# A change to a kernel

A Trainium2 kernel in Tile. Each change is traced through the code before it is run; then its result is given, and at the end why.

## The inputs

From the reference program:

~~~python
kernel_name = 'mk_adj_preln_d4_adj_64_76e23d'
~~~

The reference program's inputs, by name, type and shape:

~~~text
x: float32 [16, 1024, 64]
adj: float32 [16, 1024, 1024]
nodemask: bool [16, 1024]
L0_gnn_t: float32 []
L0_gnn_W1: float32 [128, 64]
L0_gnn_b1: float32 [64]
L0_gnn_W2: float32 [64, 64]
L0_gnn_b2: float32 [64]
L0_gnn_E1: float32 [128, 64]
L0_gnn_be1: float32 [64]
L0_gnn_E2: float32 [64, 1]
L0_gnn_be2: float32 [1]
L2_gnn_W1: float32 [64, 128]
L2_gnn_b1: float32 [128]
L2_gnn_W2: float32 [128, 64]
L2_gnn_b2: float32 [64]
L3_gnn_W_neighbors: float32 [64, 64]
L3_gnn_W_self: float32 [64, 64]
L3_gnn_bias: float32 [1, 64]
~~~

## The kernel

This version passes the check below. Parts that the changes do not touch are left out, as marked.

~~~python
from contextlib import ExitStack
import concourse.bass as bass
import concourse.tile as tile
from concourse import mybir
from concourse._compat import with_exitstack
F32 = mybir.dt.float32
F16 = mybir.dt.float16
BF = mybir.dt.bfloat16
I32 = mybir.dt.int32
U16 = mybir.dt.uint16
U8 = mybir.dt.uint8
AF = mybir.ActivationFunctionType
ALU = mybir.AluOpType
AX = mybir.AxisListType
P = 128
C = 64
NB = 8
N = 1024
G = 32
L = 32
NCG = 16
NK = 6
NP = 4
T_THRESH = 10.0
F_ID, F_SW, F_ROW, F_LIDX, F_SGN, F_S2, F_RK, F_END = 0, 128, 380, 385, 386, 387, 403, 915
B_SW, B_SW2, B_LB, B_END = 0, 252, 504, 3576
H_ID, H_OFF, H_ONE, H_G, H_PI, H_END = 0, 128, 256, 384, 516, 1028
I16 = mybir.dt.int16
GROUPS = [
# ... lines 30 to 35 left out
BIG = 1e30
E_ID, E_ONE, E_CAP, E_LOW, E_CN, E_HALF, E_Q, E_END = 0, 128, 256, 264, 272, 280, 288, 352
J_ID, J_BIG, J_OFF, J_ST, J_ROW, J_ONE, J_PI, J_NI, J_NEG, J_END = 0, 128, 256, 384, 896, 1920, 2048, 2176, 2184, 2312
PLACES = [21, 19, 17, 16, 15, 13, 12, 11]
PACKS, NPACK = [(0, 0, 21, 2, 64), (1, 0, 23, 1, 32), (1, 32, 24, 4, 24), (2, 0, 28, 10, 12)], 3
LISTS = [40, 24, 24, 16, 16, 16, 16, 16]
FIRST = [0, 40, 64, 112, 144, 176]
KB = 4
def _wanted(cap, low):
    places = set()
    for m in range(low, cap + 1):
        above = (cap + 1) // 2 - (m + 1) // 2
        places |= {above + k * (m - 1) // 4 for k in (1, 2, 3)} | {above - k * (1 - m) // 4 for k in (1, 2, 3)}
    return sorted(places)
def _network(cap, low, above):
    n = 1
    while n < cap:
# ... lines 53 to 64 left out
    live, kept = set(_wanted(cap, low)), []
# ... lines 66 to 73 left out
def _patterns(items):
# ... lines 75 to 93 left out
    return out
def _program(cap, low, above, homes):
    home, out = [0] * cap, []
    for layer, flips in zip(_network(cap, low, above), homes.split(), strict=True):
        pairs = sorted({(home[i], home[j]) for i, j, _, _ in layer})
        steps, moved = ([], []), []
        for (s, u), flip in zip(pairs, flips, strict=True):
            some = [c for c in layer if (home[c[0]], home[c[1]]) == (s, u)]
            for greater in (True, False):
                moves = flip in ("bi" if greater else "bj")
                to = (s if greater else u) ^ moves
                for first, dims in _patterns([(i, j) for i, j, a, b in some if (a if greater else b)]):
                    steps[0 if moves else 1].append((greater, s, u, to, first, dims))
                moved += [c[0 if greater else 1] for c in some if moves]
        for e in moved:
            home[e] ^= 1
        out += steps[0] + steps[1]
    return out, [(home[q], q, e) for e, q in enumerate(_wanted(cap, low))]
QT = sum(len(_wanted(cap, low)) * n for _, n, cap, low, *_ in GROUPS)
@with_exitstack
def general_path(ctx: ExitStack, tc: tile.TileContext, t: dict, out: bass.AP):
    nc = tc.nc
    x_in, adj, nodemask = t["x"], t["adj"], t["nodemask"]
    B = x_in.shape[0]
    const = ctx.enter_context(tc.tile_pool(name="const", bufs=1))
    loads = ctx.enter_context(tc.tile_pool(name="loads", bufs=3))
    graph = ctx.enter_context(tc.tile_pool(name="graph", bufs=1))
    nodes = ctx.enter_context(tc.tile_pool(name="nodes", bufs=2))
    srt = ctx.enter_context(tc.tile_pool(name="srt", bufs=2))
    wpool = ctx.enter_context(tc.tile_pool(name="wpool", bufs=2))
    work = ctx.enter_context(tc.tile_pool(name="work", bufs=2))
    rows = ctx.enter_context(tc.tile_pool(name="rows", bufs=1))
    psum = ctx.enter_context(tc.tile_pool(name="psum", bufs=1, space=bass.MemoryType.PSUM))
    dram = ctx.enter_context(tc.tile_pool(name="dram", bufs=2, space=bass.MemoryType.DRAM))
    def bank(dt=F32):
        return psum.tile([P, 2048 // mybir.dt.size(dt)], dt, tag="t", name="pt", bufs=2)
    def big(shape, dt):
        return work.tile(shape, dt, tag="big", name="big", bufs=4)
    def mid(shape, dt):
        return work.tile(shape, dt, tag="mid", name="mid", bufs=4)
    cf = const.tile([P, F_END], F32, name="cf")
    nc.sync.dma_start(cf, t["cf"])
    cb = const.tile([P, B_END], BF, name="cb")
    nc.scalar.dma_start(cb, t["cb"])
    ch = const.tile([P, H_END], F16, name="ch")
    nc.scalar.dma_start(ch, t["ch"])
    identf, identh = cf[:, F_ID:F_ID + P], ch[:, H_ID:H_ID + P]
# ... lines 141 to 147 left out
    def swin(table, o):
        return table[:, 124 - o:252 - o]
    sw_f, sw_b, sw_b256 = cf[:, F_SW:F_SW + 252], cb[:, B_SW:B_SW + 252], cb[:, B_SW2:B_SW2 + 252]
    eps = const.tile([P, 1], F32, name="eps")
    nc.vector.memset(eps, 1e-5)
    def weight(name, n):
        w = const.tile([n, t[name].shape[1]], F32, name=name)
        nc.gpsimd.dma_start(w, t[name])
        return w
    def column(name, n):
        w = const.tile([n, 1], F32, name=name)
        nc.gpsimd.dma_start(w, t[name].rearrange("(n o) -> n o", o=1))
        return w
    def along(name, src):
        w = const.tile([P, C], F32, name=name)
        nc.gpsimd.dma_start(w, bass.AP(tensor=src.tensor, offset=src.offset, ap=[[0, P], [1, C]]))
        return w[:, None, :].to_broadcast([P, NB, C])
# ... lines 165 to 170 left out
    mask8 = const.tile([B * NB, P], U8, name="mask8")
    nc.gpsimd.dma_start(mask8, nodemask.rearrange("b (i p) -> (b i) p", p=P))
    maskf = const.tile([B * NB, P], F32, name="maskf")
# ... lines 174 to 176 left out
    mask = const.tile([P, B, NB], F32, name="mask")
    nc.vector.tensor_copy(mask.rearrange("p b i -> p (b i)"), pm[:, :B * NB])
    def preln(x):
        ha = nodes.tile([P, NB, C + 1], F32, name="ha")
        s = nodes.tile([P, 4, NB], F32, name="stat")
# ... lines 182 to 194 left out
    def transposed(h, dst):
        for q in range(2):
            p = bank()
            for u in range(4):
                nc.tensor.transpose(p[:C, u * P:(u + 1) * P], h[:, 4 * q + u, :C], identf)
            nc.scalar.copy(dst[:, q * 512:(q + 1) * 512], p[:C, :])
    def messages(h, adjt, dst, p0):
        for q in range(2):
            p = bank()
            for j in range(NB):
                nc.tensor.matmul(p[p0:p0 + C, :], h[:, j, :C], adjt[:, j, q * 512:(q + 1) * 512],
                                 start=j == 0, stop=j == NB - 1)
            nc.scalar.copy(dst[:, q * 512:(q + 1) * 512], p[p0:p0 + C, :])
    def per_node(p, lhs, w):
        for i in range(NB):
            nc.tensor.matmul(p[:, i * C:(i + 1) * C], lhs[:, i * P:(i + 1) * P], w, start=True, stop=True)
        return p.rearrange("p (i c) -> p i c", c=C)
    def load_graph(b):
        adjt = graph.tile([P, NB, N], F32, name="adjt")
        validt = graph.tile([P, NB, N], F16, name="validt")
        rems = [work.tile([P, NB // 2, N], U8, tag="cd", name="rem") for _ in range(2)]
        for i in range(NB):
            a = loads.tile([P, N], F32, name="a")
# ... lines 218 to 232 left out
            si = nodes.tile([P, 2], I32, name="si")
            nc.vector.tensor_scalar(si[:, 0:1], cum[:, N - 1:N], 1.0, None, op0=ALU.add)
            nc.vector.tensor_scalar(si[:, 1:2], si[:, 0:1], 1, None, op0=ALU.arith_shift_right)
            sf = nodes.tile([P, 4], F32, name="sf")
# ... lines 237 to 255 left out
        deg = graph.tile([P, 3, NB], F32, name="deg")
# ... lines 257 to 264 left out
        ha = preln(x)
# ... lines 266 to 276 left out
    def layer1(x, adjt):
        ha = preln(x)
        den = nodes.tile([P, NB], F32, name="den")
# ... lines 280 to 299 left out
    def network(key, pay):
        def exchange(a, b, lo, hi, pa, pb, plo, phi, shape):
# ... lines 302 to 306 left out
            m = srt.tile([P, 512], F16, name="sm", bufs=1)
            d = srt.tile([P, 512], F16, name="sd", bufs=1)
# ... lines 309 to 317 left out
        def fresh():
            return (srt.tile([P, 512], F32, name="sk"),
                    None if pay is None else srt.tile([P, 512], F16, name="sp"))
        def step(size, mirror):
            nonlocal key, pay
            h = size // 2
            k2, p2 = fresh()
            def halves(v):
                if v is None:
                    return None, None
                v = v.rearrange("p (u v) -> p u v", v=size)
                return v[:, :, :h], (v[:, :, size - 1:h - 1:-1] if mirror else v[:, :, h:])
            (a, b), (lo, hi), (pa, pb), (plo, phi) = map(halves, (key, k2, pay, p2))
            exchange(a, b, lo, hi, pa, pb, plo, phi, (512 // size, h))
            key, pay = k2, p2
# ... lines 333 to 357 left out
    def rank_nodes(ha):
        key = srt.tile([P, 512], F32, name="sk")
# ... lines 360 to 374 left out
        scratch = dram.tile([G, C, L], F32, name="scratch")
# ... lines 376 to 378 left out
        split = srt.tile([P, 3, NCG, L], BF, name="split", bufs=1)
# ... lines 380 to 383 left out
        key = srt.tile([P, 512], F32, name="sk")
# ... lines 385 to 399 left out
        buk = srt.tile([P, NB, NCG, 4], F16, name="buk", bufs=1)
        bits = srt.tile([P, NP, NB, NCG, 4], F16, name="bits", bufs=1)
# ... lines 402 to 412 left out
    def positions(validt):
        kb = rows.tile([P, NK, N], F16, name="kb")
        kr = rows.tile([P, 512], F16, name="kr")
        coef = rows.tile([P, 512], F32, name="coef")
# ... lines 417 to 436 left out
    def bucket_weights(cg, buk, bits):
        bk = buk[:, :, cg, None, :]
        oh = wpool.tile([P, NB, G + 1, 4], BF, name="oh")
        nc.vector.tensor_tensor(oh, bk.to_broadcast([P, NB, G + 1, 4]),
                                iota_g[:, None].to_broadcast([P, NB, G + 1, 4]), ALU.is_equal)
        below = wpool.tile([P, NB, G, 4], BF, name="below")
        nc.vector.tensor_tensor(below, bk.to_broadcast([P, NB, G, 4]),
                                iota_g[:, None, 1:].to_broadcast([P, NB, G, 4]), ALU.is_lt)
        edge = wpool.tile([P, NB, G, 4], BF, name="edge", bufs=1)
        nc.vector.tensor_tensor(edge, oh[:, :, 1:], oh[:, :, :G], ALU.subtract)
        pieces = [wpool.tile([P, NB, G, 4], BF, name="piece", bufs=5) for _ in range(NP)]
# ... lines 448 to 452 left out
    def ts(o, a, s0, op0, s1=None, op1=None):
        if op1 is None:
            nc.vector.tensor_scalar(o, a, s0, None, op0=op0)
        else:
            nc.vector.tensor_scalar(o, a, s0, s1, op0=op0, op1=op1)
    SHR, AND = ALU.logical_shift_right, ALU.bitwise_and
    def bit_counts(w):
        c1, c2, c4, u = (rows.tile([P, 512], U16, name=n) for n in ("c1", "c2", "c4", "tmp"))
        tt = nc.vector.tensor_tensor
        ts(u, w, 1, SHR, 0x5555, AND)
        tt(c1, w, u, ALU.subtract)
        ts(u, c1, 2, SHR, 0x3333, AND)
        ts(c2, c1, 0x3333, AND)
        tt(c2, c2, u, ALU.add)
        ts(u, c2, 4, SHR)
        tt(c4, c2, u, ALU.add)
        ts(c4, c4, 0x0F0F, AND)
        return c1, c2, c4, u
    def select_bit(w0, w1, r):
        tt = nc.vector.tensor_tensor
        m, s, v = (rows.tile([P, 512], U16, name=n) for n in ("m", "s", "v"))
        def descend(n, first=False):
            tt(m, r, v, ALU.is_ge)
            tt(v, v, m, ALU.mult)
            tt(r, r, v, ALU.subtract)
            if first:
                ts(s, m, float(n), ALU.mult)
            else:
                ts(v, m, float(n), ALU.mult)
                tt(s, s, v, ALU.add)
# ... lines 483 to 489 left out
        top = rows.tile([P, 512], U16, name="top")
# ... lines 491 to 499 left out
        place = rows.tile([P, 512], BF, name="place", bufs=2)
        tt(place, s, top, ALU.add)
        return place
    def quantiles(ha, validt, split, buk, bits, kb, kr, coef):
        res = nodes.tile([P, NB, C], F32, name="res", bufs=1)
        for cgp in range(NCG // 2):
            acc = [psum.tile([P, 512], F32, name=n) for n in ("cu", "h0", "h1")]
            below_k = []
            for tl in range(4):
# ... lines 509 to 511 left out
                cd = work.tile([P, 2 + NP, 512], F16, name="cd")
                for i, w in enumerate(weights):
                    p = psum.tile([P, 512], F32, name="pg", bufs=2)
# ... lines 515 to 522 left out
                for k in range(NK):
                    pr = work.tile([P, 1 + NP, 512], BF, name="pr")
# ... lines 525 to 532 left out
            w0, w1, r = (rows.tile([P, 512], U16, name=n) for n in ("w0", "w1", "r"))
# ... lines 534 to 537 left out
            val = psum.tile([P, 512], F32, name="val")
            for tl in range(4):
                g, h = divmod(tl, 2)
                cg = 2 * cgp + g
                if h == 0:
                    tab = work.tile([P, 3, L, 4], BF, name="tab")
# ... lines 544 to 567 left out
            def part(v, h):
                v = v[:, 4 * h:4 * h + 4, :C].rearrange("p f (c g) -> p f g c", g=NCG)
                return v[:, :, 2 * cgp:2 * cgp + 2, :]
# ... lines 571 to 574 left out
        ha = preln(x)
        split, buk, bits = rank_nodes(ha)
        res = quantiles(ha, validt, split, buk, bits, *positions(validt))
        rt = big([P, N], F32)
# ... lines 579 to 590 left out
        ha = preln(x)
# ... lines 592 to 602 left out
    for b in range(B):
        x = nodes.tile([P, NB, C], F32, name="x")
        nc.gpsimd.dma_start(x, x_in[b].rearrange("(i p) c -> p i c", p=P))
        adjt, validt, inv_deg = load_graph(b)
        layer0(x, adjt)
        layer1(x, adjt)
        layer2(b, x, validt)
        layer3(x, adjt, inv_deg)
        nc.gpsimd.dma_start(out[b].rearrange("(i p) c -> p i c", p=P), x)
@with_exitstack
def direct_path(ctx: ExitStack, tc: tile.TileContext, t: dict, out: bass.AP, flag):
    nc = tc.nc
    x_in, adj, nodemask = t["x"], t["adj"], t["nodemask"]
    B = x_in.shape[0]
    const = ctx.enter_context(tc.tile_pool(name="const", bufs=1))
    loads = ctx.enter_context(tc.tile_pool(name="loads", bufs=2))
    graph = ctx.enter_context(tc.tile_pool(name="graph", bufs=1))
    nodes = ctx.enter_context(tc.tile_pool(name="nodes", bufs=2))
    lists = ctx.enter_context(tc.tile_pool(name="lists", bufs=2))
    work = ctx.enter_context(tc.tile_pool(name="work", bufs=2))
    raws = ctx.enter_context(tc.tile_pool(name="raws", bufs=1))
    psum = ctx.enter_context(tc.tile_pool(name="psum", bufs=1, space=bass.MemoryType.PSUM))
    dram = ctx.enter_context(tc.tile_pool(name="dram", bufs=2, space=bass.MemoryType.DRAM))
    tt, ts, act = nc.vector.tensor_tensor, nc.vector.tensor_scalar, nc.scalar.activation
    cf = const.tile([P, E_END], F32, name="ef")
    nc.sync.dma_start(cf, t["ef"])
    ch = const.tile([P, J_END], F16, name="eh")
    nc.scalar.dma_start(ch, t["eh"])
    identf, onesf = cf[:, E_ID:E_ID + P], cf[:, E_ONE:E_ONE + P]
    cap8, low8, cn8, half8 = (cf[:, e:e + NB] for e in (E_CAP, E_LOW, E_CN, E_HALF))
    identh, big_i, offdiag, minus_i = (ch[:, e:e + P] for e in (J_ID, J_BIG, J_OFF, J_NEG))
    stair, pidx = ch[:, J_ST:J_ST + N // 2], ch[:, J_PI:J_PI + P]
    nid = ch[:, J_NI:J_NI + NB]
    jrow, onerow = ch[0:1, J_ROW:J_ROW + N], ch[0:1, J_ONE:J_ONE + P]
    cols = const.tile([P, 8], F32, name="cols")
    eps, none, wcol = cols[:, :1], cols[:, 1:3], cols[:, 3:6]
    nc.vector.memset(eps, 1e-5)
    bad = const.tile([P, NB], F32, name="bad")
    nc.vector.memset(bad, 0.0)
    over_all = const.tile([P, NB], F32, name="over_all")
    nc.vector.memset(over_all, 0.0)
    def weight(name, n):
        w = const.tile([n, t[name].shape[1]], F32, name=name)
        nc.gpsimd.dma_start(w, t[name])
        return w
    def column(name, n, twice=1):
        w = const.tile([twice * n, 1], F32, name=name)
        for u in range(twice):
            nc.gpsimd.dma_start(w[u * n:(u + 1) * n], t[name].rearrange("(n o) -> n o", o=1))
        return w
    def both_halves(name, apart=0):
        w = const.tile([P, t[name].shape[1] + apart], F32, name=name)
        if apart:
            nc.vector.memset(w, 0.0)
        for u in range(2):
            nc.gpsimd.dma_start(w[u * C:(u + 1) * C, u * apart:u * apart + t[name].shape[1]], t[name])
        return w
    def row(name, src):
        w = const.tile([1, C], F32, name=name)
        nc.gpsimd.dma_start(w, bass.AP(tensor=src.tensor, offset=src.offset, ap=[[C, 1], [1, C]]))
        return w[:, None, :].to_broadcast([1, NB, C])
    w01, w02 = weight("L0_gnn_W1", 2 * C), both_halves("L0_gnn_W2", C)
    b01, b02 = column("L0_gnn_b1", C, 2), row("b02", t["L0_gnn_b2"])
    w21, w22 = both_halves("L2_gnn_W1"), weight("L2_gnn_W2", P)
    b21, b22 = column("L2_gnn_b1", P), row("b22", t["L2_gnn_b2"])
    w3n, w3s = both_halves("L3_gnn_W_neighbors", C), both_halves("L3_gnn_W_self", C)
    b3 = row("b3", t["L3_gnn_bias"])
    mask8 = lists.tile([B * NB, P], U8, tag="nbt", name="mask8")
    nc.gpsimd.dma_start(mask8, nodemask.rearrange("b (i p) -> (b i) p", p=P))
    maskf = lists.tile([B * NB, P], F32, tag="ab", name="maskf")
    nc.vector.tensor_copy(maskf, mask8)
    pm = psum.tile([P, 512], F32, tag="t", name="pt", bufs=3)
    nc.tensor.transpose(pm[:, :B * NB], maskf, identf[:B * NB, :B * NB])
    mask = const.tile([P, B, NB], F32, name="mask")
    nc.vector.tensor_copy(mask.rearrange("p b i -> p (b i)"), pm[:, :B * NB])
    class Clock:
        dve = pe = act = pool = 0.0
    clk = Clock()
    def after(dve=0.0, pe=0.0, act=0.0, lat=0.3):
        clk.dve += dve
        at = clk.dve
        if pe:
            clk.pe = at = max(clk.pe, at) + pe
        if act:
            clk.act = at = max(clk.act, at) + act
        return at + lat
    def bank(dt=F32):
        return psum.tile([P, 2048 // mybir.dt.size(dt)], dt, tag="t", name="pt", bufs=3)
    def bank2():
        return psum.tile([P, N], F32, tag="t2", name="pt2", bufs=2)
    def big(u, shape):
        return work.tile(shape, F32, tag=f"big{u}", name="big", bufs=1)
    def mid(u, shape):
        return work.tile(shape, F32, tag=f"mid{u}", name="mid", bufs=2)
    def preln(u, x, ha):
        s = nodes.tile([P, 4, NB], F32, name="stat")
# ... lines 699 to 703 left out
        act(sq, xc, AF.Square)
        yield after(1.5, act=0.65, lat=1.2)
        nc.vector.tensor_reduce(s[:, 2], sq, AX.X, ALU.add)
        act(s[:, 3], s[:, 2], AF.Sqrt, bias=eps, scale=1.0 / C)
        yield after(0.7, act=1.0, lat=1.5)
        nc.vector.reciprocal(s[:, 2], s[:, 3])
        tt(xc, xc, s[:, 2, :, None].to_broadcast([P, NB, C]), ALU.mult)
        act(ha[:, :, :C], xc, AF.Relu)
        yield after(0.9, act=0.65)
    def transposed(h, dst):
        for q in range(2):
            p = bank()
            for u in range(4):
                nc.tensor.transpose(p[:C, u * P:(u + 1) * P], h[:, 4 * q + u, :C], identf)
            nc.scalar.copy(dst[:, q * 512:(q + 1) * 512], p[:C, :])
        clk.pe = max(clk.pe, clk.dve) + 3
        clk.act = max(clk.act, clk.pe) + 1.2
    def messages(h, adjt, dst, p0, n=C):
        p = bank2()
        for j in range(NB):
            for q in range(2):
                s = slice(q * 512, (q + 1) * 512)
                nc.tensor.matmul(p[p0:p0 + n, s], h[:, j, :n], adjt[:, j, s], start=j == 0, stop=j == NB - 1)
        nc.scalar.copy(dst, p[p0:p0 + n, :])
    def paired(hs, dst):
        p = bank()
        for q in range(4):
            for e, h in enumerate(hs):
                nc.tensor.matmul(p[:, q * P:(q + 1) * P], h[:, 2 * q:2 * q + 2, :].rearrange("p u c -> p (u c)"), identf,
                                 start=e == 0, stop=e == len(hs) - 1)
        nc.scalar.copy(dst, p)
        clk.pe = max(clk.pe, clk.dve) + 2.0 * len(hs)
        clk.act = max(clk.act, clk.pe) + 0.7
    def per_node(p, lhs, w, n, bias=None, x=None):
        o = NB // n * C
        v = p.rearrange("p (i c) -> p i c", c=C)
        if bias is not None:
            nc.tensor.matmul(v, onesf[:1], bias, start=True, stop=False)
        if x is not None:
            nc.tensor.matmul(v, identf, x, start=False, stop=False)
        for i in range(n):
            nc.tensor.matmul(p[:, i * o:(i + 1) * o], lhs[:, i * P:(i + 1) * P], w, start=bias is None,
                             stop=bias is None or i == n - 1)
        return v
    def even(v, u):
        return v.rearrange("c (q u p) -> c u q p", u=2, p=P)[:, u]
    marks = []
    slots = const.tile([1, 8], F32, name="mark")
    opened = const.tile([1, 2], F32, name="gate")
    def gate():
        if not marks or clk.dve > marks[-1] + 3.0:
            k = len(marks)
            nc.vector.memset(slots[:, k % 8:k % 8 + 1], 0.0)
            clk.dve += 0.15
            nc.gpsimd.tensor_copy(opened[:, k % 2:k % 2 + 1], slots[:, k % 8:k % 8 + 1])
            marks.append(clk.dve)
    state = [dict() for _ in range(B)]
    done = set()
    queued = []
    def load_rows(k):
        if k < B * NB // 2:
            a = loads.tile([P, 2, N], F32, name="a", bufs=2)
            nc.sync.dma_start(a, adj[k // 4, k % 4 * 2 * P:(k % 4 + 1) * 2 * P, :].rearrange("(u p) n -> p u n", p=P))
            queued.extend((a[:, 0], a[:, 1]))
    def adjacency(b):
        g = state[b]
        adjt = graph.tile([P, NB, N], F32, name="adjt")
        nb = graph.tile([P, NB, N], F16, name="nb")
        mn = nodes.tile([P, 3, NB], F32, name="mn")
# ... lines 773 to 790 left out
        g.update(adjt=adjt, at=clk.act)
        done.add(("rows", b))
        si = nodes.tile([P, 2, NB], I32, name="si")
        sf = nodes.tile([P, 4, NB], F32, name="sf")
# ... lines 795 to 804 left out
        gone = graph.tile([P, NB, N], F16, name="gone")
        signs = nodes.tile([P, NB], F32, name="signs", bufs=1)
        def flipped(i):
            nbt = lists.tile([P, NB, P], F16, name="nbt")
            act(nbt, adjt[:, :, i * P:(i + 1) * P], AF.Sign, accum_out=signs[:, i:i + 1])
            return nbt
        nbt = flipped(0)
        waiting = None
        for i in range(NB):
            following = flipped(i + 1) if i + 1 < NB else None
            p = bank2()
            for j in range(NB):
# ... lines 817 to 819 left out
                if j == i:
                    nc.tensor.matmul(p[:, o:e], minus_i, stair[:, :e - o], start=False, stop=j % 4 == 3)
            for q in range(2):
                s = slice(q * 512, (q + 1) * 512)
                act(gone[:, i, s], p[:, s], AF.Abs, bias=sf[:, 2 + q, i:i + 1], scale=2.0)
            nbt = following
            ready = after(0, pe=3.7, act=2.4, lat=3.0)
            if waiting:
                yield waiting[1]
                ts(gone[:, waiting[0], :], gone[:, waiting[0], :], sf[:, 1, waiting[0]:waiting[0] + 1], -1.0,
                   op0=ALU.is_equal, op1=ALU.mult)
                clk.dve += 0.5
            waiting = (i, ready)
        yield waiting[1]
        ts(gone[:, waiting[0], :], gone[:, waiting[0], :], sf[:, 1, waiting[0]:waiting[0] + 1], -1.0,
           op0=ALU.is_equal, op1=ALU.mult)
        clk.dve += 0.5
        tt(signs, signs, mn[:, 2], ALU.subtract)
        tt(over_all, over_all, signs, ALU.add)
        keys_d = dram.tile([N, N], F16, name="keys_d")
        ms = nodes.tile([P, NB], F32, name="ms")
        for i in range(NB):
            p = bank2()
            for q in range(2):
                s = slice(q * 512, (q + 1) * 512)
                nc.tensor.matmul(p[:, s], big_i, nb[:, i, s], start=True, stop=False)
                nc.tensor.matmul(p[:, s], big_i, gone[:, i, s], start=False, stop=False)
                nc.tensor.matmul(p[:, s], onerow, jrow[:, s], start=False, stop=False)
                for j in range(4 * q, 4 * q + 4):
                    d = slice(j * P, (j + 1) * P)
                    nc.tensor.matmul(p[:, d], gone[:, j, i * P:(i + 1) * P], big_i, start=False,
                                     stop=j == 4 * q + 3 and i // 4 != q)
                if i // 4 == q:
                    nc.tensor.matmul(p[:, i * P:(i + 1) * P], identh, big_i, start=False, stop=True)
            if b:
                act(nb[:, i, :], p, AF.Relu)
            else:
                ts(nb[:, i, :], p, 0.0, None, op0=ALU.max)
            if i % 2:
                nc.sync.dma_start(keys_d[(i - 1) * P:(i + 1) * P].rearrange("(u p) n -> p u n", p=P), nb[:, i - 1:i + 1])
            act(p, p, AF.Sign, accum_out=ms[:, i:i + 1])
            yield after(0, pe=4.5, act=2.3) - 4.0
        mv = nodes.tile([P, NB], F32, name="mv", bufs=1)
        act(mv, ms, AF.Copy, bias=512.0, scale=0.5)
        yield clk.act + 2.0
        key = nodes.tile([P, NB], F32, name="key", bufs=1)
        nc.vector.scalar_tensor_tensor(key, ms, 512.0, cn8, op0=ALU.mult, op1=ALU.add)
        neg = nodes.tile([P, NB], F32, name="neg", bufs=1)
        ts(neg, key, -1.0, None, op0=ALU.mult)
        p = bank2()
        for q in range(2):
            spread = lists.tile([P, 4, P], F32, tag="ab", name="spread")
            tt(spread, identf[:, None, :].to_broadcast([P, 4, P]),
               key[:, 4 * q:4 * q + 4, None].to_broadcast([P, 4, P]), ALU.mult)
            nc.tensor.matmul(p[:, q * 512:(q + 1) * 512], onesf, spread.rearrange("p j m -> p (j m)"),
                             start=True, stop=True)
        over = nodes.tile([P, NB], F32, name="over", bufs=1)
        for i in range(NB):
            sink = lists.tile([P, N], F16, tag="ab", name="sink")
            act(sink, p, AF.Sign, bias=neg[:, i:i + 1], accum_out=over[:, i:i + 1])
        yield after(1.6, pe=1.3, act=10.5, lat=2.0)
        pos = nodes.tile([P, NB], I32, name="pos", bufs=5)
        ts(pos, over, 0.5, 511.5, op0=ALU.mult, op1=ALU.add)
        pi = nodes.tile([P, 2, NB], I32, name="pi", bufs=1)
        ts(pi[:, 0], pos, P - 1, None, op0=ALU.bitwise_and)
        ts(pi[:, 1], pos, 7, None, op0=ALU.arith_shift_right)
        ph = nodes.tile([P, 2, NB], F16, name="ph", bufs=1)
        nc.vector.tensor_copy(ph, pi)
        low = lists.tile([P, NB, P], F16, tag="ab", name="low")
        tt(low, pidx[:, None, :].to_broadcast([P, NB, P]), ph[:, 0, :, None].to_broadcast([P, NB, P]), ALU.is_equal)
        high = nodes.tile([P, NB, NB], F16, name="high", bufs=1)
        tt(high, pidx[:, None, :NB].to_broadcast([P, NB, NB]), ph[:, 1, :, None].to_broadcast([P, NB, NB]),
           ALU.is_equal)
        both = nodes.tile([P, 2, NB, NB], F16, name="both", bufs=1)
        tt(both[:, 0], high, nid[:, :, None].to_broadcast([P, NB, NB]), ALU.mult)
        tt(both[:, 1], high, mv[:, :, None].to_broadcast([P, NB, NB]), ALU.mult)
        p = bank()
        for i in range(NB):
            nc.tensor.matmul(p[:, :2 * NB].rearrange("p (s k) -> p s k", k=NB), low[:, i, :], both[:, :, i, :],
                             start=i == 0, stop=i == NB - 1)
        m = nodes.tile([P, NB], F32, name="m", bufs=3)
        nc.scalar.copy(m, p[:, NB:2 * NB])
        yield after(2.3, pe=1.2, act=0.2) + 1.5
        node = nodes.tile([P, NB], I32, name="node", bufs=3)
        nc.vector.tensor_copy(node, p[:, :NB])
        clk.dve += 0.1
        g.update(pos=pos, node=node, m=m, keys_d=keys_d)
        done.add(("keys", b))
    def neighbour_lists(b):
        g = state[b]
        ks = []
        def load_keys(i):
            if i < NB:
                k = lists.tile([P, N], F16, name="k", bufs=KB)
                nc.gpsimd.indirect_dma_start(k, None, g["keys_d"],
                                             bass.IndirectOffsetOnAxis(ap=g["node"][:, i:i + 1], axis=0))
                clk.pool = max(clk.pool, clk.dve) + 1.3
                ks.append((k, clk.pool + 3.5))
        gate()
        for i in range(KB):
            load_keys(i)
        index = lists.tile([P, FIRST[-1]], I32, name="index")
        pack_d = dram.tile([NPACK, P], I32, name="pack_d")
        pack = nodes.tile([P, NPACK], I32, name="pack")
        g.update(index=index, pack=pack)
        m = g["m"]
        for i in range(NB):
# ... lines 927 to 930 left out
            yield at
            nc.vector.max(out=eights[0], in_=src)
            clk.dve += 1.15
            yield clk.dve
            less, before = src.bitcast(I16), None
            for r in range(1, LISTS[i] // 8):
# ... lines 937 to 942 left out
                most = nodes.tile([P, 8], U16, name="most")
                nc.vector.max(out=most, in_=less.bitcast(U16))
                ts(eights[r], most.bitcast(I16), 0.0, least, op0=ALU.min, op1=ALU.add)
                clk.dve += 1.8
                yield clk.dve
            load_keys(i + KB)
            if i + 1 == GROUPS[k][0] + n:
                e, z = FIRST[k], FIRST[k + 1]
                to, of = (v[:, e:z].rearrange("p (s u i) -> p u s i", u=2, i=n) for v in (index, found))
                less = nodes.tile([P, 32], F32, name="less", bufs=1)[:, :(z - e) // 2]
                less = less.rearrange("p (s i) -> p s i", i=n)
                ts(less, of[:, 0], 0.0, float(N + 1), op0=ALU.is_equal, op1=ALU.mult)
                nc.vector.tensor_copy(to[:, 1], of[:, 1])
                tt(to[:, 0], less, of[:, 0], ALU.add)
# ... lines 957 to 964 left out
        s = nodes.tile([P, 2, NB], F32, name="s")
# ... lines 966 to 969 left out
        above = nodes.tile([P, 2, NB], I32, name="above")
# ... lines 971 to 974 left out
        at = nodes.tile([P, 3, NB], F32, name="at")
        for k in range(3):
            nc.vector.scalar_tensor_tensor(at[:, k], s[:, 1], (k + 1) / 4, s[:, 0], op0=ALU.mult, op1=ALU.add)
        far = lists.tile([P, 3, QT], F32, name="far", bufs=1)
# ... lines 979 to 988 left out
        yield after(1.7, act=1.7)
        while b >= 2 and ("sorts", b - 2) not in done:
            yield None
        wts = lists.tile([P, QT], F32, name="wts", bufs=2)
# ... lines 993 to 995 left out
        g.update(wts=wts)
        done.add(("lists", b))
    def layers(b):
        g = state[b]
        adjt = g["adjt"]
        x = nodes.tile([P, NB, C], F32, name="x", bufs=3)
        nc.sync.dma_start(x, x_in[b].rearrange("(i p) c -> p i c", p=P))
        yield max(g["at"], clk.dve + 3)
        ha = nodes.tile([P, NB, C + 1], F32, name="ha")
# ... lines 1005 to 1008 left out
        yield after(0, pe=10.5, act=1.1)
# ... lines 1010 to 1016 left out
        yield after(0, pe=3.4, act=2.1) + 7.0
        ha = nodes.tile([P, NB, C + 1], F32, name="ha")
# ... lines 1019 to 1028 left out
        adjt_d = dram.tile([NB, P, N], F32, name="adjt_d", bufs=5)
        deg = nodes.tile([P, 3, NB], F32, name="deg", bufs=5)
# ... lines 1031 to 1035 left out
        yield after(0, pe=14.0, act=1.1) + 6.0
        clk.act += 10
        den = nodes.tile([P, NB, 1], F32, name="den")
# ... lines 1039 to 1044 left out
        ha = nodes.tile([P, NB, C], F32, name="h2", bufs=3)
# ... lines 1046 to 1053 left out
        g.update(x=x, h2=ha, inv_deg=deg[:, 2], adjt_d=adjt_d, rows_at=clk.dve + 4)
        done.add(("layers", b))
    def gathers(b):
# ... lines 1057 to 1060 left out
        for k, (b0, n, cap, *_) in enumerate(GROUPS):
            while ("index", b, k) not in done or not (b == 0 or ("sort", b - 1, k) in done):
                yield None
            raw = raws.tile([P, cap, n * C], F32, name=f"raw{k}")
            clk.pool = max(clk.pool, clk.dve)
            for i in range(n):
                for s in (PLACES[b0 + i], PLACES[b0 + i] + 1):
                    if s < cap:
                        z = raw[:, s:cap:2, i * C:(i + 1) * C]
                        nc.scalar.copy(z, none[:, s % 2:s % 2 + 1, None].to_broadcast([P, (cap - s + 1) // 2, C]))
                        clk.act = max(clk.act, clk.dve) + 0.2 + (cap - s + 1) // 2 * C / 1400
            if k == 0:
                packed = nodes.tile([P, NPACK * C], F32, name="packed", bufs=1)
                rows_d = dram.tile([NPACK, P, C], F32, name="rows_d")
            for s in range(cap):
                if s % (4 // n) == 0 and s < PLACES[b0]:
                    gate()
                if k == 0 and s == 4:
                    for l, size in enumerate(sizes):
                        nc.gpsimd.indirect_dma_start(packed[:size, l * C:(l + 1) * C], None, h_ds[b % 3],
                                                     bass.IndirectOffsetOnAxis(ap=g["pack"][:size, l:l + 1], axis=0))
                        clk.pool += 1.39
                if k == 0 and s == 11:
                    for l, size in enumerate(sizes):
                        nc.sync.dma_start(rows_d[l, :size], packed[:size, l * C:(l + 1) * C])
                if k == 0 and s == 17:
                    for l, p0, s0, ns, nn in PACKS:
                        nc.sync.dma_start(raw[:nn, s0:s0 + ns, :],
                                          rows_d[l, p0:p0 + ns * nn].rearrange("(n s) c -> n s c", s=ns))
                for i in range(n):
                    if s >= PLACES[b0 + i]:
                        continue
                    clk.pool += 1.39
                    at = FIRST[k] + s * n + i
                    nc.gpsimd.indirect_dma_start(raw[:, s, i * C:(i + 1) * C], None, h_ds[b % 3],
                                                 bass.IndirectOffsetOnAxis(ap=g["index"][:, at:at + 1], axis=0))
                if (s + 1) % (4 // n) == 0:
                    yield clk.pool - 5
            g[f"raw{k}"] = (raw, clk.pool + 4)
            done.add(("gather", b, k))
        done.add(("gathers", b))
    def view(v, first, dims, w):
        a = v[:, first, :]
        ap = [a.ap[0], *[[s * w, c] for c, s in dims if c > 1], [1, w]]
        if len(ap) > 2 and ap[-2][0] == w:
            ap[-2:] = [[1, w * ap[-2][1]]]
        return bass.AP(tensor=a.tensor, offset=a.offset, ap=ap)
    def sorts(b):
        g = state[b]
        agg_d = dram.tile([N, C], F32, name="agg_d")
        agg = nodes.tile([P, NB, C], F32, name="agg", bufs=1)
        for k, (b0, n, cap, low, *_) in enumerate(GROUPS):
            while ("gather", b, k) not in done:
                yield None
            raw, at = g.pop(f"raw{k}")
            yield at
            w = n * C
            other = work.tile([P, cap, w], F32, tag="other", name="other", bufs=1)
            two = (raw, other)
            program, places = programs[k]
            for greater, s, u, to, (i, j), dims in program:
                vi = [(c, di) for c, di, _ in dims]
                vj = [(c, dj) for c, _, dj in dims]
                tt(view(two[to], *((i, vi) if greater else (j, vj)), w), view(two[s], i, vi, w),
                   view(two[u], j, vj, w), ALU.max if greater else ALU.min)
                size = w
                for c, *_ in dims:
                    size *= c
                clk.dve += 0.085 + size / 960
                yield clk.dve
            o = sum(len(_wanted(kk, ll)) * m for _, m, kk, ll, *_ in GROUPS[:k])
            wv = g["wts"][:, o:o + len(places) * n].rearrange("p (q i) -> p q i", i=n)
            half = nodes.tile([P, C], F32, name="half", bufs=1)
            sums = [agg[:, b0 + ii] for ii in range(n)] if n == 2 else [agg[:, b0], half]
            for e, (s, i, j) in enumerate(places):
                for ii in range(n):
                    v, wq = two[s][:, i, ii * C:(ii + 1) * C], wv[:, j, ii:ii + 1]
                    to = sums[ii if n == 2 else e % 2]
                    if e < 3 - n:
                        ts(to, v, wq, None, op0=ALU.mult)
                    else:
                        nc.vector.scalar_tensor_tensor(to, v, wq, to, op0=ALU.mult, op1=ALU.add)
                    clk.dve += 0.14
                yield clk.dve
            if n == 1:
                tt(agg[:, b0], agg[:, b0], half, ALU.add)
                clk.dve += 0.14
            done.add(("sort", b, k))
            yield clk.dve
        yield clk.dve + 2
        nc.sync.dma_start(agg_d.rearrange("(i p) c -> p i c", p=P), agg)
        g.update(agg_d=agg_d, agg_at=clk.dve + 4)
        done.add(("sorts", b))
    def tail(b):
        g = state[b]
        x, ha, adjt_d = g["x"], g["h2"], g["adjt_d"]
        yield g["agg_at"]
        res = nodes.tile([P, NB, C], F32, name="res", bufs=1)
        for i in range(NB):
            nc.gpsimd.indirect_dma_start(res[:, i, :], None, g["agg_d"],
                                         bass.IndirectOffsetOnAxis(ap=g["pos"][:, i:i + 1], axis=0))
        clk.pool = max(clk.pool, clk.dve) + 10.5
        yield clk.pool + 3.5
        rt = mid(1, [P, 512])
        paired((ha, res), rt)
        h1 = big(1, [P, N])
        for u in range(2):
            p = bank()
            nc.tensor.matmul(p, w21[u * C:(u + 1) * C], rt[u * C:(u + 1) * C], start=True, stop=True)
            act(even(h1, u), p.rearrange("p (q m) -> p q m", m=P), AF.Relu, bias=b21)
        y = per_node(bank(), h1, w22, 8, b22)
        yield after(0, pe=6.5, act=2.1) + 6.0
        o = mid(1, [P, NB, C])
        tt(o, y, mask[:, b, :, None].to_broadcast([P, NB, C]), ALU.mult)
        tt(x, x, o, ALU.add)
        clk.dve += 1.4
        ats = []
        def load_part(k):
            if k < NB:
                a = loads.tile([P, N], F32, name="at", bufs=3)
                nc.sync.dma_start(a, adjt_d[k])
                ats.append(a)
        for k in range(3):
            load_part(k)
        ha = nodes.tile([P, NB, C], F32, name="ha")
        yield from preln(1, x, ha)
        ht = mid(1, [P, 512])
        paired((ha,), ht)
        nc.scalar.copy(x, per_node(bank(), ht, w3s, 4, b3, x))
        yield after(0, pe=3.5, act=0.6, lat=3.0)
        p = psum.tile([P, 512], F32, name="tm")
        for j in range(NB):
            for q in range(2):
                nc.tensor.matmul(p[q * C:(q + 1) * C, :], ha[:, j, :], even(ats[j], q),
                                 start=j == 0, stop=j == NB - 1)
            load_part(j + 3)
            clk.pe = max(clk.pe, clk.dve) + 1.3
            if j < NB - 1:
                yield clk.dve + 4.0
        mt = mid(1, [P, 512])
        nc.scalar.copy(mt, p)
        yield after(0, act=0.6) + 0.1
        zn = per_node(bank(), mt, w3n, 4)
        yield after(0, pe=2.6, lat=5.0)
        o = mid(1, [P, NB, C])
        tt(o, zn, g["inv_deg"][:, :, None].to_broadcast([P, NB, C]), ALU.mult)
        tt(x, x, o, ALU.add)
        clk.dve += 1.4
        yield clk.dve + 6
        nc.sync.dma_start(out[b].rearrange("(i p) c -> p i c", p=P), x)
        state[b].clear()
        done.add(("tail", b))
    for k, w in enumerate((0.25, 0.5, 0.25)):
        nc.vector.memset(wcol[:, k:k + 1], w)
    nc.vector.memset(none[:, :1], BIG)
    nc.vector.memset(none[:, 1:], 0.0)
    sizes = [max(p0 + ns * nn for l, p0, _, ns, nn in PACKS if l == k) for k in range(NPACK)]
    found = const.tile([P, FIRST[-1]], F32, name="found")
    nc.vector.memset(found, 0.0)
    programs = [_program(*group[2:]) for group in GROUPS]
    edge = lists.tile([1, 2, C], F32, tag="ab", name="edge")
    nc.vector.memset(edge[:, 0], 0.0)
    nc.vector.memset(edge[:, 1], BIG)
    h_ds = [dram.tile([N + 2, C], F32, name=f"h_d{k}", bufs=1) for k in range(3)]
    for h_d in h_ds:
        nc.gpsimd.dma_start(h_d[:1], edge[:, 0])
        nc.gpsimd.dma_start(h_d[N + 1:], edge[:, 1])
    def over_graphs(step, *needs):
        for b in range(B):
            while any(b >= back and (what, b - back) not in done for what, back in needs):
                yield None
            yield from step(b)
    streams = [
# ... lines 1234 to 1237 left out
        over_graphs(neighbour_lists, ("keys", 0), ("gathers", 2), ("sorts", 3)),
        over_graphs(sorts, ("lists", 0)),
    ]
    for k in range(2):
        load_rows(k)
    with tc.manual_schedule():
        ready = [0.0] * len(streams)
        while streams:
            soonest = None
            for k, at in enumerate(ready):
                if at is not None and at > clk.dve:
                    soonest = at if soonest is None else min(at, soonest)
                    continue
# ... lines 1251 to 1254 left out
                ready[k] = said
                if said is not None:
                    break
            else:
                assert soonest is not None
                clk.dve = soonest
    one = nodes.tile([P, 2], F32, name="one", bufs=1)
    nc.vector.tensor_reduce(one[:, :1], over_all, AX.X, ALU.add)
    ts(one[:, :1], one[:, :1], -1.0, float(B * NB), op0=ALU.mult, op1=ALU.add)
    nc.vector.tensor_reduce(one[:, 1:], bad, AX.X, ALU.max)
    tt(one[:, :1], one[:, :1], one[:, 1:], ALU.add)
    p = bank()
    nc.tensor.matmul(p[:1, :1], one[:, :1], onesf[:, :1], start=True, stop=True)
    ts(flag, p[:1, :1], 1.0, None, op0=ALU.min)
@with_exitstack
def kernel_body(ctx: ExitStack, tc: tile.TileContext, t: dict, out: bass.AP):
    nc = tc.nc
    pool = ctx.enter_context(tc.tile_pool(name="flag", bufs=1))
    flag = pool.tile([1, 1], I32, name="flag")
    direct_path(tc, t, out, flag)
    many = nc.values_load(flag[:1, :1], min_val=0, max_val=P)
    with tc.If(many > 0):
        general_path(tc, t, out)
def _constants():
    import numpy as np
    p = np.arange(P)
    ef = np.zeros((P, E_END), np.float32)
    ef[p, E_ID + p] = 1
    ef[:, E_ONE:E_ONE + P] = 1
    e = E_Q
    for b0, n, cap, low, *_ in GROUPS:
        ef[:, E_CAP + b0:E_CAP + b0 + n] = PLACES[b0:b0 + n]
        ef[:, E_LOW + b0:E_LOW + b0 + n] = low
        ef[:, E_HALF + b0:E_HALF + b0 + n] = (cap + 1) // 2
        for q in _wanted(cap, low):
            ef[:, e] = q
            e += 1
    for _, _, s0, ns, nn in PACKS:
        ef[:nn, E_CAP] = s0 + ns
    ef[:, E_CN:E_CN + NB] = 512 * N + N - 1 - (p[:, None] + P * np.arange(NB))
    eh = np.zeros((P, J_END), np.float32)
    eh[p, J_ID + p] = 1
    eh[p, J_BIG + p] = 2048
    eh[p, J_NEG + p] = -1
    eh[:, J_OFF:J_OFF + P] = 1
    eh[p, J_OFF + p] = 0
    eh[:, J_ST:J_ST + N // 2] = p[:, None] < np.arange(N // 2)
    eh[p, J_ST + p] = 2050
    eh[0, J_ROW:J_ROW + N] = np.arange(N) - 2047
    eh[0, J_ONE:J_ONE + P] = 1
    eh[:, J_PI:J_PI + P] = p
    eh[:, J_NI:J_NI + NB] = p[:, None] + P * np.arange(NB)
    return {**_general_constants(), "ef": ef, "eh": eh.astype(np.float16)}
def _general_constants():
    import ml_dtypes
    import numpy as np
    p = np.arange(P)
    cf = np.zeros((P, F_END), np.float32)
    cf[p, F_ID + p] = 1
    cf[p, F_SW + 124 + p % 4] = 1
    k = p % 32 // 4
    used = k < NK
    q = np.where(used, k // 2 + 1, 0)
    w = np.where(used, np.array([0.25, 0.5, 0.25, 0])[np.minimum(k // 2, 3)], 0)
    cf[:, F_ROW] = q
    cf[:, F_ROW + 1] = np.where(used, 3 * (k % 2), 0) - q
    cf[:, F_ROW + 2] = -q
    cf[:, F_ROW + 3] = np.where(k % 2, w, -w) / 4
    cf[:, F_ROW + 4] = np.where(k % 2, 0, w)
    cf[:, F_LIDX] = p // 4
    cf[:, F_SGN] = np.where(p < C, 1024, -1024)
    col = p % 64 // 32 * 8 + p // 64 * 4 + p % 4
    cf[p[used], F_S2 + col[used]] = 1
    f = np.arange(512)
    cf[:C, F_RK:F_RK + 512] = f
    cf[C:, F_RK:F_RK + 512] = f - 1023
    cb = np.zeros((P, B_END), np.float32)
    cb[p, B_SW + 124 + p % 4] = 1
    cb[p, B_SW2 + 124 + p % 4] = 256
    for tl in range(4):
        for i in range(NK):
            for c in range(P):
                cb[32 * tl + 4 * i + c % 4, B_LB + (6 * tl + i) * P + c] = 1
    ch = np.zeros((P, H_END), np.float32)
    ch[p, H_ID + p] = 1
    ch[:, H_OFF:H_OFF + P] = 1
    ch[p, H_OFF + p] = 0
    ch[:, H_ONE:H_ONE + P] = 1
    ch[:, H_G:H_G + 132] = np.repeat(np.arange(-1, G), 4)
    ch[:C, H_PI:H_PI + 512] = f
    ch[C:, H_PI:H_PI + 512] = 512 + f
    return {"cf": cf, "cb": cb.astype(ml_dtypes.bfloat16), "ch": ch.astype(np.float16)}
_INS = ['x', 'adj', 'nodemask', 'L0_gnn_W1', 'L0_gnn_b1', 'L0_gnn_W2', 'L0_gnn_b2', 'L2_gnn_W1', 'L2_gnn_b1',
        'L2_gnn_W2', 'L2_gnn_b2', 'L3_gnn_W_neighbors', 'L3_gnn_W_self', 'L3_gnn_bias']
def kernel(**inputs):
# ... lines 1350 to 1359 left out
    for name, a in given.items():
        arrays[f"in_{name}_dram"] = a
        t[name] = nc.dram_tensor(f"in_{name}_dram", a.shape, _mybir.dt.from_np(a.dtype), kind="ExternalInput").ap()
    out = nc.dram_tensor("out_0_dram", given["x"].shape, _mybir.dt.float32, kind="ExternalOutput").ap()
# ... lines 1364 to 1368 left out
~~~

## The check

Each version is built for the chip and then run in the instruction-level simulator with its race detector on. The run must end, and the outputs must be finite and agree with the reference within bounds. A version can fail by a data race, a semaphore race, a deadlock, NaN or inf, wrong values, a read of memory that it has not written, or a refusal by the build. The simulator fills memory that was never written with NaN and refuses most reads of bytes that still belong to an earlier tile. Tile gives a tile its slot at its first write; tiles of one tag take their slots in the order in which the code first writes them, while other ready work may be reordered; a deadlock over slots is found when the kernel is built. The race detector takes semaphore waits and drains, with what follows from them, as order. Queue order serves between TensorE's matmuls and transposes, except in the row-tile case below; on another engine it does not order a compute instruction's write after an earlier compute instruction's read, whatever the distance. It also counts as data races, when nothing orders them, two engines on one PSUM bank and 32-partition quadrant, reads included; two matmuls from different row tiles of one tiling mode into one bank and quadrant; and two Pool instructions in which different Q7 cores both read or both write the same 16 partitions, the cores being counted from each operand's start partition. A wait on an engine's compute instruction covers its earlier compute instructions. Most reads of SBUF or PSUM bytes last written under another tensor's name are refused, padding included.

## Change 1, to the kernel above

~~~diff
--- before.py
+++ after.py
@@ -632,7 +632,7 @@
     cap8, low8, cn8, half8 = (cf[:, e:e + NB] for e in (E_CAP, E_LOW, E_CN, E_HALF))
     identh, big_i, offdiag, minus_i = (ch[:, e:e + P] for e in (J_ID, J_BIG, J_OFF, J_NEG))
     stair, pidx = ch[:, J_ST:J_ST + N // 2], ch[:, J_PI:J_PI + P]
-    nid = ch[:, J_NI:J_NI + NB]
+    nid, iota = ch[:, J_NI:J_NI + NB], ch[:, J_ROW:J_ROW + N]
     jrow, onerow = ch[0:1, J_ROW:J_ROW + N], ch[0:1, J_ONE:J_ONE + P]
     cols = const.tile([P, 8], F32, name="cols")
     eps, none, wcol = cols[:, :1], cols[:, 1:3], cols[:, 3:6]
@@ -669,7 +669,7 @@
     b3 = row("b3", t["L3_gnn_bias"])
     mask8 = lists.tile([B * NB, P], U8, tag="nbt", name="mask8")
     nc.gpsimd.dma_start(mask8, nodemask.rearrange("b (i p) -> (b i) p", p=P))
-    maskf = lists.tile([B * NB, P], F32, tag="ab", name="maskf")
+    maskf = lists.tile([B * NB, P], F32, tag="nbt", name="maskf")
     nc.vector.tensor_copy(maskf, mask8)
     pm = psum.tile([P, 512], F32, tag="t", name="pt", bufs=3)
     nc.tensor.transpose(pm[:, :B * NB], maskf, identf[:B * NB, :B * NB])
@@ -868,24 +868,24 @@
         ts(neg, key, -1.0, None, op0=ALU.mult)
         p = bank2()
         for q in range(2):
-            spread = lists.tile([P, 4, P], F32, tag="ab", name="spread")
+            spread = lists.tile([P, 4, P], F32, tag="nbt", name="spread")
             tt(spread, identf[:, None, :].to_broadcast([P, 4, P]),
                key[:, 4 * q:4 * q + 4, None].to_broadcast([P, 4, P]), ALU.mult)
             nc.tensor.matmul(p[:, q * 512:(q + 1) * 512], onesf, spread.rearrange("p j m -> p (j m)"),
                              start=True, stop=True)
         over = nodes.tile([P, NB], F32, name="over", bufs=1)
         for i in range(NB):
-            sink = lists.tile([P, N], F16, tag="ab", name="sink")
+            sink = lists.tile([P, N], F16, tag="nbt", name="sink")
             act(sink, p, AF.Sign, bias=neg[:, i:i + 1], accum_out=over[:, i:i + 1])
         yield after(1.6, pe=1.3, act=10.5, lat=2.0)
-        pos = nodes.tile([P, NB], I32, name="pos", bufs=5)
+        pos = nodes.tile([P, NB], I32, name="pos", bufs=1)
         ts(pos, over, 0.5, 511.5, op0=ALU.mult, op1=ALU.add)
         pi = nodes.tile([P, 2, NB], I32, name="pi", bufs=1)
         ts(pi[:, 0], pos, P - 1, None, op0=ALU.bitwise_and)
         ts(pi[:, 1], pos, 7, None, op0=ALU.arith_shift_right)
         ph = nodes.tile([P, 2, NB], F16, name="ph", bufs=1)
         nc.vector.tensor_copy(ph, pi)
-        low = lists.tile([P, NB, P], F16, tag="ab", name="low")
+        low = lists.tile([P, NB, P], F16, tag="nbt", name="low")
         tt(low, pidx[:, None, :].to_broadcast([P, NB, P]), ph[:, 0, :, None].to_broadcast([P, NB, P]), ALU.is_equal)
         high = nodes.tile([P, NB, NB], F16, name="high", bufs=1)
         tt(high, pidx[:, None, :NB].to_broadcast([P, NB, NB]), ph[:, 1, :, None].to_broadcast([P, NB, NB]),
@@ -902,8 +902,10 @@
         yield after(2.3, pe=1.2, act=0.2) + 1.5
         node = nodes.tile([P, NB], I32, name="node", bufs=3)
         nc.vector.tensor_copy(node, p[:, :NB])
+        place = nodes.tile([P, NB], F32, name="place", bufs=5)
+        ts(place, p[:, :NB], -2047.0, None, op0=ALU.add)
         clk.dve += 0.1
-        g.update(pos=pos, node=node, m=m, keys_d=keys_d)
+        g.update(place=place, node=node, m=m, keys_d=keys_d)
         done.add(("keys", b))
     def neighbour_lists(b):
         g = state[b]
@@ -1107,7 +1109,6 @@
         return bass.AP(tensor=a.tensor, offset=a.offset, ap=ap)
     def sorts(b):
         g = state[b]
-        agg_d = dram.tile([N, C], F32, name="agg_d")
         agg = nodes.tile([P, NB, C], F32, name="agg", bufs=1)
         for k, (b0, n, cap, low, *_) in enumerate(GROUPS):
             while ("gather", b, k) not in done:
@@ -1147,29 +1148,33 @@
                 clk.dve += 0.14
             done.add(("sort", b, k))
             yield clk.dve
-        yield clk.dve + 2
-        nc.sync.dma_start(agg_d.rearrange("(i p) c -> p i c", p=P), agg)
-        g.update(agg_d=agg_d, agg_at=clk.dve + 4)
+        g.update(agg=agg)
         done.add(("sorts", b))
     def tail(b):
         g = state[b]
         x, ha, adjt_d = g["x"], g["h2"], g["adjt_d"]
-        yield g["agg_at"]
-        res = nodes.tile([P, NB, C], F32, name="res", bufs=1)
-        for i in range(NB):
-            nc.gpsimd.indirect_dma_start(res[:, i, :], None, g["agg_d"],
-                                         bass.IndirectOffsetOnAxis(ap=g["pos"][:, i:i + 1], axis=0))
-        clk.pool = max(clk.pool, clk.dve) + 10.5
-        yield clk.pool + 3.5
+        yield clk.dve + 1.0
+        agg = g["agg"]
+        p = psum.tile([P, 512], F32, name="tm")
+        for q in range(4):
+            nc.tensor.matmul(p[:, q * P:(q + 1) * P], ha[:, 2 * q:2 * q + 2, :].rearrange("p u c -> p (u c)"), identf,
+                             start=True, stop=False)
+        clk.pe = max(clk.pe, clk.dve) + 2
+        for k in range(NB):
+            for u in range(2):
+                hot = lists.tile([P, 512], F32, name="hot")
+                ts(hot.rearrange("p (q m) -> p q m", m=P), even(iota, u), g["place"][:, k:k + 1], None, op0=ALU.is_equal)
+                nc.tensor.matmul(p[u * C:(u + 1) * C, :], agg[:, k, :], hot, start=False, stop=k == NB - 1)
+            yield after(0.8, pe=1.5) - 1.5
         rt = mid(1, [P, 512])
-        paired((ha, res), rt)
+        nc.scalar.copy(rt, p)
         h1 = big(1, [P, N])
         for u in range(2):
             p = bank()
             nc.tensor.matmul(p, w21[u * C:(u + 1) * C], rt[u * C:(u + 1) * C], start=True, stop=True)
             act(even(h1, u), p.rearrange("p (q m) -> p q m", m=P), AF.Relu, bias=b21)
         y = per_node(bank(), h1, w22, 8, b22)
-        yield after(0, pe=6.5, act=2.1) + 6.0
+        yield after(0, pe=6.5, act=3.2) + 6.0
         o = mid(1, [P, NB, C])
         tt(o, y, mask[:, b, :, None].to_broadcast([P, NB, C]), ALU.mult)
         tt(x, x, o, ALU.add)
@@ -1218,7 +1223,7 @@
     found = const.tile([P, FIRST[-1]], F32, name="found")
     nc.vector.memset(found, 0.0)
     programs = [_program(*group[2:]) for group in GROUPS]
-    edge = lists.tile([1, 2, C], F32, tag="ab", name="edge")
+    edge = lists.tile([1, 2, C], F32, tag="nbt", name="edge")
     nc.vector.memset(edge[:, 0], 0.0)
     nc.vector.memset(edge[:, 1], BIG)
     h_ds = [dram.tile([N + 2, C], F32, name=f"h_d{k}", bufs=1) for k in range(3)]
@@ -1300,7 +1305,7 @@
     eh[p, J_OFF + p] = 0
     eh[:, J_ST:J_ST + N // 2] = p[:, None] < np.arange(N // 2)
     eh[p, J_ST + p] = 2050
-    eh[0, J_ROW:J_ROW + N] = np.arange(N) - 2047
+    eh[:, J_ROW:J_ROW + N] = np.arange(N) - 2047
     eh[0, J_ONE:J_ONE + P] = 1
     eh[:, J_PI:J_PI + P] = p
     eh[:, J_NI:J_NI + NB] = p[:, None] + P * np.arange(NB)
~~~

### Trace

1. The hunks in order.
- `iota = ch[:, J_ROW:J_ROW + N]`: a [128, 1024] F16 view of the constant tile.
- `maskf`, `spread`, `sink`, `low`, `edge`: moved from tag "ab" to tag "nbt" in `lists` (bufs=2).
- `pos`: bufs 5 to 1, no longer handed on through `g`.
- `place`: a new [P, 8] F32 tile, bufs=5, from `p[:, :NB]` minus 2047.
- `sorts`: the `agg_d` DRAM tile and its store are removed; `g.update(agg=agg)` hands on the SBUF tile (bufs=1).
- `tail`: `res` and eight indirect gathers are removed; a "tm" PSUM bank is filled by four identity matmuls and sixteen one-hot matmuls with new `hot` tiles. The clock figure of the next phase changes.
- `_constants`: J_ROW is filled on all rows.

2. J_ROW. `eh[:, J_ROW:J_ROW + N] = np.arange(N) - 2047` gives -2047 to -1024 on every partition. These are exact in F16. `jrow` still takes only partition 0 and sees the same numbers. `iota` is therefore defined on all 128 partitions by the `eh` load.

3. Tag "nbt". The sizes per partition are `nbt` 8·128·2 = 2048 bytes, `spread` 4·128·4 = 2048, `sink` 2048, `low` 2048, and `maskf` 512. The slot stays 2048 bytes, and "ab" loses its two slots. Could two slots deadlock? At the start, `mask8` takes one and `maskf` the other; `edge` needs `mask8` released, and its reader is the copy to `maskf`, which is earlier. In `adjacency`, `flipped(i+1)` is written while `nbt` i is still to be read: exactly two live, as before. After i = 7 the last one is read by printed or elided matmuls before `spread` is written; the two spreads, eight sinks and `low` follow one after another, each with its readers already issued. No cycle shows there.

4. `pos`. Its readers are now the two `ts` lines into `pi`, in the same generator before the next graph writes it. One slot is enough.

5. `place`. The printed matmul with `low` and `both[:, 0]` leaves in `p[partition, k]` the node id at sorted position 128k + partition. `node` is copied from the same columns. Subtracting 2047 makes it comparable with `iota`. VectorE reads PSUM and writes SBUF, which is legal, with one PSUM input. Position row matches `agg[:, k, :]`, since the old store used `(i p) c` and the old gather used `pos`.

6. Space. `hot` adds two slots of 2048 bytes, the same as the "ab" slots removed; `res` frees 2048; `place` adds five small slots while `pos` frees four. PSUM: tag "t" 3 banks, "t2" two tiles of two banks, "tm" 1, so 8 in all. The first "tm" tile is read by `nc.scalar.copy(rt, p)` before the later "tm" in the same tail is written. No growth beyond the limit.

7. `agg` lifetime. There is one slot, and the readers are now the one-hot matmuls of tail b. Could `sorts(b+1)` write `agg` before those reads are traced? Under the manual schedule that could stall VectorE ahead of the `hot` writes. `sorts(b+1)` must first run the whole comparison network of group 0, with a yield per step, while the tail needs eight yields near one microsecond apart after `sorts` b. The order of the streams is partly left out, so this stays possible only in principle; nothing printed makes it happen.

8. One-hot operand shapes. `even(iota, u)` is [128, 4, 128] with blocks 2q+u. `hot` viewed as (q, m) matches. `agg[:, k, :]` is [128, 64], giving output rows u·64 to u·64+63, 512 columns, one bank. The two values of u use different column tiles and different quadrants, with all 128 contraction rows. Legal.

9. The accumulation in the "tm" bank. The seed lines are:
`nc.tensor.matmul(p[:, q * P:(q + 1) * P], ha[...], identf, start=True, stop=False)` for q = 0, 1, 2, 3.
One [P, 512] F32 tile is exactly one 2 KiB bank, and each matmul covers all four quadrants. Question: do the four quarter seeds all survive until the one-hot matmuls add to them? The Trainium skill, on the PSUM page, states that a starting matmul clears the written-bits over the whole bank for the quadrants it writes, not merely its own columns, and leaves the data.
- q = 0: bits cleared, then set on columns 0–127.
- q = 1: all bits cleared, set on 128–255. Columns 0–127 keep data with bits clear.
- q = 2: only 256–383 are set.
- q = 3: only 384–511 are set.

10. First one-hot trip, k = 0, u = 0: `nc.tensor.matmul(p[0:64, :], agg[:, 0, :], hot, start=False, ...)` over 512 columns. Columns 384–511 are added to `ha`. Columns 0–383 have clear bits, so they are overwritten by the product, and the `ha` seed there is lost. u = 1 does the same on partitions 64–127. Middle trip k = 4: all bits are set, so it adds. Last trip k = 7 adds and stops. The bank ends with `ha + agg` for q = 3 (node blocks 6 and 7) and `agg` alone for blocks 0 to 5.

11. Comparison with the passing form: `paired` has q outside and e inside, so each quarter finishes its two matmuls before the next start clears the bits, and its data are never added to again. In the new code, accumulation comes after all four starts, so that protection is gone.

12. Consequence. `rt` feeds `w21`, Relu, `w22`, and `o` is added into `x`. Three quarters of the nodes lack the `ha` term, a full Relu-normalised feature, in the first product. All values are finite; no uninitialised bytes are read, since every column was written. TensorE queue order covers the writes among themselves, and the copy to `rt` follows by dependency, so no race arises from this.

13. Removed waits. The store of `agg` and the gathers went together with `agg_d`; no other printed reader of `agg_d` or `res` remains. `hot` has two slots, each written by VectorE and read by one matmul, ordered by Tile.

14. Weighing. The lost seeds of step 10 are certain on every schedule and every graph; the `agg` slot order of step 7 is only a possibility with no printed path to it. The build should succeed and the run should end, with the outputs off for nodes in blocks 0–5. The forecast is wrong values.

Verdict before the run: it gives wrong values (chance of passing: 4 in 100).

### Result

The version deadlocked.

~~~text
DeadlockException: Deadlock detected!
Tile agg_7827 (needed by I-8201, InstTensorScalarPtr from kernel.py::1141) is waiting for a slot of tag 'agg' (without tag= or offset=, a tile's tag is its name) of pool 'nodes' (bufs=1); all of that tag's slots are held by agg_6223.
If the tiles on a line above must be live at the same time, raise bufs= for their tag or give some of them another tag.
  line 1369, in kernel: with _tile.TileContext(nc) as tc:
~~~

## Trying a fix

Step 7: agg_7827, wanted by I-8201 at line 1141, is the next graph's `agg`; agg_6223 holds the only slot until tail's one-hot matmuls have run. Only the write of `agg` must wait for them; a second slot would leave that order open. Steps 9–10's lost seeds need mending too.

~~~diff
--- before.py
+++ after.py
@@ -1132,4 +1132,6 @@
             o = sum(len(_wanted(kk, ll)) * m for _, m, kk, ll, *_ in GROUPS[:k])
             wv = g["wts"][:, o:o + len(places) * n].rearrange("p (q i) -> p q i", i=n)
+            while b and ("mixed", b - 1) not in done:
+                yield None
             half = nodes.tile([P, C], F32, name="half", bufs=1)
             sums = [agg[:, b0 + ii] for ii in range(n)] if n == 2 else [agg[:, b0], half]
@@ -1159,5 +1161,5 @@
         for q in range(4):
             nc.tensor.matmul(p[:, q * P:(q + 1) * P], ha[:, 2 * q:2 * q + 2, :].rearrange("p u c -> p (u c)"), identf,
-                             start=True, stop=False)
+                             start=q == 0, stop=False)
         clk.pe = max(clk.pe, clk.dve) + 2
         for k in range(NB):
@@ -1167,4 +1169,5 @@
                 nc.tensor.matmul(p[u * C:(u + 1) * C, :], agg[:, k, :], hot, start=False, stop=k == NB - 1)
             yield after(0.8, pe=1.5) - 1.5
+        done.add(("mixed", b))
         rt = mid(1, [P, 512])
         nc.scalar.copy(rt, p)
~~~

Every reader of one `agg` is now traced before the next graph's first write, without another byte of SBUF. The wait points only to an earlier graph, so a circle of generators is unlikely, though the stream list is partly left out. Only seed q = 0 clears the bank; the other three overwrite clear columns and set their bits, so all four seeds survive. A further slot conflict among the moved tags remains the main risk. Chance of passing: 84 in 100.

The patched version passed the check.

The run confirms that the wait and the new start flag together pass; it was not on a chip. No run tested the `start=q == 0` hunk alone, so the loss of seeds stays argued from the rule. The wait cures the slot fault. It gives up one overlap: the weighted sums of a graph no longer start before the earlier tail's one-hot matmuls are traced. A need `("tail", 1)` on the `sorts` stream would also put the reads first, with more waiting; that was not run, and the needs of the other streams are partly left out.

## Why change 1 failed

A slot is free for its next tile only once every reader of the old tile can run ahead of the new tile's first write; the check's terms fix the slot at that write. Before the change the last reader of `agg`, its store to `agg_d`, stood inside `sorts(b)`, so one generator traced it before the next graph. After it the last readers were the one-hot matmuls of `tail(b)`, and nothing kept the first write of `agg` in `sorts(b + 1)` behind them. That the blocked write also held up the `hot` writes on VectorE is inferred.

On a chip. The build stops while the instructions are being ordered, so no program exists and nothing reaches a chip.

The trace in hindsight. Step 7 failed. It asked the right question, then closed it on "nothing printed makes it happen", assuming that the eight-yield tail would outrun a sorting network. The printed `over_graphs(sorts, ("lists", 0))` names no tail, and inside `sorts` only `("gather", b, k)` is awaited.

Step 13 counted the waits that went with `agg_d` but missed that the removed store was what ended the life of `agg` inside `sorts(b)`. Step 14 then ranked the stall below the seeds, and its forecast that the build should succeed was wrong.

The second fault, steps 9 to 11, rests on the rule of the Trainium skill's PSUM page that step 9 gives. The build stopped before any values were computed, so no run showed it.

To carry over. When a change moves the last read of a one-slot tile into another hand-scheduled stream, look for a line that keeps the next first write behind that read; an estimate of which stream is faster does not close it.
